# A change to a kernel

A Trainium2 kernel in Tile. Each change is traced through the code before it is run; then its result is given, and at the end why.

## The kernel

This version passes the check below. Lines that stand in the diff are not repeated here, as marked.

~~~python
from contextlib import ExitStack
import concourse.bass as bass
import concourse.tile as tile
from concourse import mybir
from concourse.masks import make_identity
from concourse._compat import with_exitstack
F32 = mybir.dt.float32
BF16 = mybir.dt.bfloat16
AF = mybir.ActivationFunctionType
ALU = mybir.AluOpType
AX = mybir.AxisListType
P = 128
T = 512
NST = 16
NTAP = 4
RANK = 8
GROUP = 16
HEAD = 64
@with_exitstack
def kernel_body(
    ctx: ExitStack,
    tc: tile.TileContext,
    x: bass.AP,
    norm_g: bass.AP,
    norm_b: bass.AP,
    in_w: bass.AP,
    conv_w: bass.AP,
    conv_b: bass.AP,
    xp_w: bass.AP,
    dt_w: bass.AP,
    dt_b: bass.AP,
    a_log: bass.AP,
    d_par: bass.AP,
    op_w: bass.AP,
    proj_w: bass.AP,
    proj_b: bass.AP,
    skip: bass.AP,
    wqk: bass.AP,
    wv: bass.AP,
    b_qkv: bass.AP,
    w_out: bass.AP,
    b_out: bass.AP,
    out: bass.AP,
):
    nc = tc.nc
    B, C, L = x.shape
    NC = C // P
    NT = L // T
    DI = conv_b.shape[0]
    NH = DI // P
    SUB = T // P
    LANE = 32
    CUT = T - T // 4
    BLK = 32
    KS = P // BLK
    NQ = NST // KS
    NJ = P // BLK
    const = ctx.enter_context(tc.tile_pool(name="const", bufs=1))
    small = ctx.enter_context(tc.tile_pool(name="small", bufs=2))
    wk = ctx.enter_context(tc.tile_pool(name="wk", bufs=2))
    LEAD = 2
    dram = ctx.enter_context(tc.tile_pool(name="dram", bufs=2, space=bass.MemoryType.DRAM))
    ps_y = ctx.enter_context(tc.tile_pool(name="ps_y", bufs=1, space=bass.MemoryType.PSUM))
# ... lines 64 to 87 stand in the diff
        out=grp, in_=grp, compare_op=ALU.is_ge, fill=0.0, base=0,
        pattern=[[-GROUP, P // GROUP], [0, GROUP]], channel_multiplier=1,
    )
    nc.gpsimd.affine_select(
        out=grp, in_=grp, compare_op=ALU.is_ge, fill=0.0, base=GROUP - 1,
        pattern=[[GROUP, P // GROUP], [0, GROUP]], channel_multiplier=-1,
    )
    grp = grp.rearrange("p g i -> p (g i)")
    sel = const.tile([P, NQ, KS, BLK], BF16, tag="sel", name="sel")
    nc.vector.memset(sel, 0.0)
    for i in range(1, 4):
        r = slice(i * LANE, (i + 1) * LANE)
        nc.vector.tensor_copy(
            sel[r].rearrange("p q k i -> p (q k) i"),
            ident[r, i * LANE : i * LANE + NST].unsqueeze(2).to_broadcast([LANE, NST, BLK]),
        )
    sel = sel.rearrange("p q k i -> p q (k i)")
    minus = const.tile([P, P], BF16, tag="minus", name="minus")
    nc.vector.memset(minus, 0.0)
    nc.vector.tensor_scalar(minus[2 * LANE :, :], ident[2 * LANE :, :], -1.0, None, ALU.mult)
    fold = const.tile([P, BLK], F32, tag="fold", name="fold")
    for k in range(KS):
        r = slice(k * BLK, (k + 1) * BLK)
        nc.vector.tensor_copy(fold[r, :], ident[r, r])
    eps = const.tile([P, 1], F32, tag="eps", name="eps")
    nc.vector.memset(eps, 1e-5)
    mhalf = const.tile([P, NC], F32, tag="mhalf", name="mhalf")
    nc.vector.memset(mhalf, -0.5)
    def column(v, n, name):
        t = const.tile([P, n], F32, tag=name, name=name)
        nc.scalar.dma_start(t, v.rearrange("(c p) -> p c", p=P))
        return t
    def rows(v, t, queue=nc.scalar):
        queue.dma_start(t, v.rearrange("(c p) f -> p c f", p=P))
        return t
    def const_rows(v, name):
        return rows(v, const.tile([P, v.shape[0] // P, v.shape[1]], F32, tag=name, name=name))
    w_cv = const.tile([P, NTAP, DI], F32, tag="w_cv", name="w_cv")
    w_x = wk.tile([P, DI], F32, tag="bx", name="w_x", bufs=3)
    nc.scalar.dma_start(w_x, in_w[:, 0:DI])
    conv_bc = wk.tile([P, NTAP, DI], F32, tag="h", name="conv_bc", bufs=2)
    nc.scalar.dma_start(conv_bc, conv_w.partition_broadcast(P))
    nc.vector.tensor_tensor(w_cv, conv_bc, w_x.unsqueeze(1).to_broadcast([P, NTAP, DI]), ALU.mult)
    w_z = const.tile([P, DI], F32, tag="w_z", name="w_z")
    nc.scalar.dma_start(w_z, in_w[:, DI : 2 * DI])
    cb = column(conv_b, NH, "cb")
    w_xp = const.tile([P, NH, P], F32, tag="w_xp", name="w_xp")
    nc.vector.memset(w_xp, 0.0)
    for i in range(1, 4):
        nc.scalar.dma_start(
            w_xp[:, :, i * LANE : i * LANE + NST],
            xp_w[:, RANK + NST : RANK + 2 * NST].rearrange("(c p) f -> p c f", p=P),
        )
    nc.scalar.dma_start(
# ... lines 142 to 149 stand in the diff
    for e in range(NH):
        nc.vector.tensor_scalar(dg[:, e, :], ident, dpar[:, e : e + 1], None, ALU.mult)
    g_sb = column(norm_g, NC, "g_sb")
    b_sb = column(norm_b, NC, "b_sb")
    a_sb = rows(a_log, wk.tile([P, NH, NST], F32, tag="sq", name="a_sb", bufs=4))
    w_op = const_rows(op_w, "w_op")
    sk = const.tile([P, 1], F32, tag="sk", name="sk")
    nc.scalar.dma_start(sk, skip.partition_broadcast(P))
    w_pr = const_rows(proj_w, "w_pr")
    pb = column(proj_b, NC, "pb")
    w_qk = const_rows(wqk, "w_qk")
    bqk = const.tile([P, 2 * C], BF16, tag="bqk", name="bqk")
    b_all = wk.tile([P, 2 * C], F32, tag="bx", name="b_all", bufs=3)
    nc.scalar.dma_start(b_all, b_qkv[0 : 2 * C].partition_broadcast(P))
    bv = column(b_qkv[2 * C : 3 * C], NC, "bv")
    bo = column(b_out, NC, "bo")
    nc.vector.tensor_copy(bqk, b_all)
    for i in (2, 3):
        r = slice(i * LANE, P)
        nc.vector.tensor_tensor(b_all[r, :], b_all[r, :], bqk[r, :], ALU.subtract)
        nc.vector.tensor_copy(bqk[r, :], b_all[r, :])
    a_k = wk.tile([P, NH, KS, NQ], F32, tag="sq", name="a_k", bufs=4)
    nc.scalar.activation(a_k, a_sb.rearrange("p e (q k) -> p e k q", k=KS), AF.Exp)
    nc.vector.tensor_scalar(a_k, a_k, -1.0, None, ALU.mult)
    a_t = const.tile([P, NH, NJ, NQ], F32, tag="a_t", name="a_t")
    for k in range(KS):
        for j in range(NJ):
            nc.sync.dma_start(
                a_t[k * BLK : (k + 1) * BLK, :, j, :], a_k[j * BLK : (j + 1) * BLK, :, k, :]
            )
    for o in range(NC):
        pw = work_bank(f"pw_{o}")
        for c in range(NC):
            mm(
                pw[:, 0:1], w_pr[:, c, o * P : (o + 1) * P], b_sb[:, c : c + 1],
                start=(c == 0), stop=(c == NC - 1),
            )
        nc.vector.tensor_tensor(pb[:, o : o + 1], pb[:, o : o + 1], pw[:, 0:1], ALU.add)
    for c in range(NC):
        nc.vector.tensor_scalar(w_pr[:, c, :], w_pr[:, c, :], g_sb[:, c : c + 1], None, ALU.mult)
    def stats_tile(name):
        return small.tile([P, NC, NT, 6], F32, tag="stats", name=name)
    def stats_end(stats, name):
        mv = small.tile([P, NC, 2], F32, tag="mv", name=f"mv_{name}")
        for c in range(NC):
            nc.vector.bn_aggr(mv[:, c, :], stats[:, c, :, :].rearrange("p t s -> p (t s)"))
        cm = small.tile([P, NC], F32, tag="cm", name=f"cm_{name}")
        nc.vector.tensor_copy(cm, mv[:, :, 0])
        pm = work_bank(f"pm_{name}")
        mm(pm[:, 0:NC], grp, cm, start=True, stop=True)
        gm = small.tile([P, NC], F32, tag="gm", name=f"gm_{name}")
        nc.vector.tensor_copy(gm, pm[:, 0:NC])
        dev = small.tile([P, NC], F32, tag="dev", name=f"dev_{name}")
        nc.vector.tensor_tensor(dev, cm, gm, ALU.subtract)
        nc.vector.tensor_tensor(dev, dev, dev, ALU.mult)
        nc.vector.tensor_tensor(dev, dev, mv[:, :, 1], ALU.add)
        pv = work_bank(f"pv_{name}")
# ... lines 207 to 212 stand in the diff
        nc.vector.tensor_scalar(ngm, gm, -1.0, None, ALU.mult)
        nc.vector.tensor_tensor(off, ngm, gr, ALU.mult)
        return gr, off, ngm
    def group_norm(dst, xt, norm):
        gr, off, _ = norm
        for c in range(NC):
            nc.scalar.activation(
# ... lines 220 to 253 stand in the diff
                nc.scalar.activation(
                    v[:, c, :], v[:, c, :], AF.Identity,
# ... lines 256 to 266 stand in the diff
            nc.gpsimd.tensor_copy(xn[:, :, 0 : NTAP - 1], prev_pad)
        yield from group_norm(body, body, norm)
        yield from layer_norm(body, f"a_{b}_{t}", True)
        nc.gpsimd.tensor_copy(pad, xn[:, :, T : T + NTAP - 1])
# ... lines 271 to 327 stand in the diff
        d_rows = dram.tile([P, NH, T], F32, tag=f"d_rows{v}", name=f"d_rows{v}_{nm}")
        nc.sync.dma_start(d_rows, f["both"][:, v])
        f["d_rows", v] = d_rows
    def spread(f, e, nm):
        d = wk.tile([P, 2, NJ, T], F32, tag="d_all", name=f"d_all_{nm}_{e}")
        for v in range(2):
            src = f["d_rows", v].rearrange("(j i) e t -> i e j t", i=BLK)[:, e]
            for k in range(KS):
                nc.sync.dma_start(d[k * BLK : (k + 1) * BLK, v], src)
        f["d_all", e] = d
    def mixers(f, nm):
        pd = work_bank(f"pd_{nm}")
        for e in range(NH):
# ... lines 341 to 357 stand in the diff
    BEHIND = [s + 1 for s in AWAY]
    def place(g):
        n, r = divmod(g, SLOTS)
# ... lines 361 to 384 stand in the diff
        dAs[k] = ps_d.tile([P, T], F32, tag="dA", name=f"dA_{k}")
        nc.scalar.activation(
            dAs[k], fs[n]["d_all", e][:, 0, j, :], AF.Exp, scale=a_t[:, e, j, q : q + 1]
        )
    def drive(g):
        n, e, q, jj = place(g)
        bxs[g] = wk.tile([P, 2, T], F32, tag="bx", name=f"bx_{g}", bufs=3)
        nc.gpsimd.tensor_tensor(
            bxs[g], fs[n]["d_all", e][:, 1, jj * 2 : jj * 2 + 2, :], bc(b_all[g // JJ], 2), ALU.mult
        )
    def slot(g, last, after):
        n, e, q, jj = place(g)
        b, t, c = steps[n]
        if g + 2 < last:
            drive(g + 2)
        if jj == 0:
# ... lines 401 to 406 stand in the diff
            nc.vector.tensor_tensor_scan(
                h[:, j, :], dAs.pop(2 * g + i), bxs[g][:, i, :],
                0.0 if t == 0 else st[:, c, e, q, j : j + 1], ALU.mult, ALU.add,
            )
            if 2 * g + i + LEAD < 2 * last:
                decay(2 * g + i + LEAD)
            if i == 0 and g and (g - 1) % SLOTS not in BEHIND:
                product(g - 1, last)
        del bxs[g]
        if jj == JJ - 1:
            nc.gpsimd.tensor_copy(st[:, c, e, q, :], h[:, :, T - 1])
            nc.gpsimd.tensor_tensor(
                h[:, :, CUT:], h[:, :, CUT:], bc(c_sb.pop(g // JJ), NJ), ALU.mult
            )
        if g % SLOTS in BEHIND:
            product(g, last)
        after()
    def product(g, last):
# ... lines 425 to 432 stand in the diff
            fold_states(g)
    def fold_states(g):
        n, e, q, _ = place(g)
        if q == 0:
            ys[n, e] = ps_y.tile([P, T], F32, tag="y", name=f"y_{n}_{e}")
            mm(ys[n, e], dg[:, e, :], fs[n]["xz"][:, 0, e, :], start=True, stop=False)
        h = hs.pop(g // JJ)
# ... lines 440 to 453 stand in the diff
            mm(f["po"], w_op[:, e, :], f["xz"][:, 1, e, :], start=(e == 0), stop=(e == NH - 1))
# ... lines 455 to 485 stand in the diff
                        start=True, stop=False,
                    )
                    for c in range(NC):
                        mm(
# ... lines 490 to 549 stand in the diff
                    pm[:, 0:1], m2[:, p, o * P : (o + 1) * P], bv[:, p : p + 1],
                    start=(p == 0), stop=False,
                )
            for m in range(NC):
                mm(
# ... lines 555 to 581 stand in the diff
    fs = [{} for _ in steps]
    xn, pads = {}, {}
    norms, stats1, x1s = {}, {}, {}
    st = const.tile([P, NC, NH, NQ, NJ], F32, tag="st", name="st")
    def run(pieces):
        for _ in pieces:
            pass
    def input_norm(b):
        stats = stats_tile(f"st0_{b}")
        yield from stats0(stats, b)
        norms[b] = stats_end(stats, f"a{b}")
        yield
    def tile_norm(b, t):
        xn[b, t] = wk.tile([P, NC, NTAP - 1 + T], F32, tag="xn", name=f"xn_{b}_{t}", bufs=3)
        pads[b, t] = small.tile([P, NC, NTAP - 1], F32, tag="pad", name=f"pad_{b}_{t}")
        yield from normed(
            xn[b, t], pads[b, t], pads[b, t - 1] if t else None, b, t, norms[b]
        )
    def leave(b, t):
        if t == 0:
            stats1[b] = stats_tile(f"st1_{b}")
            x1s[b] = [
                dram.tile([P, NC, T], F32, tag="x1", name=f"x1_{b}_{i}", bufs=3 * NT)
                for i in range(NT)
            ]
        ym = xn[b, t][:, :, NTAP - 1 : NTAP - 1 + T]
        yield from projected(ym, stats1[b], x1s[b][t], b, t)
        if t == NT - 1:
            yield
            norms[b, 1] = stats_end(stats1[b], f"b{b}")
            add_to(rest, attention(b, x1s[b], norms[b, 1]))
            yield
    def step_inputs(n):
        b, t, c = steps[n]
# ... lines 616 to 631 stand in the diff
    run(tile_norm(0, 0))
    for n in range(2):
        run(step_inputs(n))
        silu(n)
    run(mixers(fs[0], names[0]))
    time_banks(fs[0], names[0])
    time_steps(fs[0], names[0])
    for v in range(2):
        to_rows(fs[0], v, names[0])
    spread(fs[0], 0, names[0])
    run(mixers(fs[1], names[1]))
# ... lines 643 to 655 stand in the diff
            nxt = fs[n + 1] if n + 1 < N else None
# ... lines 657 to 725 stand in the diff
    with_skip(fs[N - 1], xn[B - 1, NT - 1], NC - 1)
    add_to(late, leave(B - 1, NT - 1))
    while late or rest:
        one(late) or one(rest)
def kernel(**inputs):
    import numpy as _np
    import concourse.bacc as _bacc
    import concourse.tile as _tile
    from concourse import mybir as _mybir
    from concourse.bass_utils import run_bass_kernel_spmd as _run
    a = {k: _np.asarray(v) for k, v in inputs.items()}
    x = a["x"]
    n_b, n_c, hh, ww = x.shape
    l0 = {k[8:]: v for k, v in a.items() if k.startswith("L0_conv_")}
    l1 = {k[8:]: v for k, v in a.items() if k.startswith("L1_conv_")}
    heads = n_c // HEAD
    laid = {
        "x": x.reshape(n_b, n_c, hh * ww),
        "norm_g": l0["norm_g"],
        "norm_b": l0["norm_b"],
        "in_w": l0["in_proj_w"].T,
        "conv_w": l0["conv_w"].T,
        "conv_b": l0["conv_b"],
        "xp_w": l0["x_proj_w"].T,
        "dt_w": l0["dt_proj_w"].T,
        "dt_b": l0["dt_proj_b"],
        "a_log": l0["A_log"],
        "d_par": l0["D_param"],
        "op_w": l0["out_proj_w"].T,
        "proj_w": l0["proj_w"].T,
        "proj_b": l0["proj_b"],
        "skip": l0["skip_scale"],
        "wqk": l1["w_qkv"][: 2 * n_c].T,
        "wv": l1["w_qkv"][2 * n_c :],
        "b_qkv": l1["b_qkv"],
        "w_out": l1["w_out"].reshape(n_c, HEAD, heads).transpose(2, 1, 0).reshape(n_c, n_c),
        "b_out": l1["b_out"],
    }
    nc = _bacc.Bacc("TRN2", target_bir_lowering=False, num_devices=1)
    arrays, args = {}, []
    for name, v in laid.items():
        v = _np.ascontiguousarray(v)
        arrays[f"in_{name}_dram"] = v
        args.append(
            nc.dram_tensor(f"in_{name}_dram", v.shape, _mybir.dt.from_np(v.dtype), kind="ExternalInput").ap()
        )
    args.append(
        nc.dram_tensor("out_0_dram", (n_b, n_c, hh * ww), _mybir.dt.from_np(_np.dtype("float32")), kind="ExternalOutput").ap()
    )
    with _tile.TileContext(nc) as tc:
        kernel_body(tc, *args)
    r = _run(nc, [arrays], core_ids=[0])
    return r.results[0]["out_0_dram"].reshape(n_b, n_c, hh, ww)
~~~

## The check

Each version is built for the chip and then run in the instruction-level simulator with its race detector on. The run must end, and the outputs must be finite and agree with the reference within bounds. A version can fail by a data race, a semaphore race, a deadlock, NaN or inf, wrong values, a read of memory that it has not written, or a refusal by the build. The simulator fills memory that was never written with NaN and refuses most reads of bytes that still belong to an earlier tile. Tile gives a tile its slot at its first write; tiles of one tag take their slots in the order in which the code first writes them, while other ready work may be reordered; a deadlock over slots is found when the kernel is built.

## Change 1, to the kernel above

~~~diff
--- before.py
+++ after.py
@@ -64,24 +64,59 @@
     ps_c = ctx.enter_context(tc.tile_pool(name="ps_c", bufs=1, space=bass.MemoryType.PSUM))
     ps_d = ctx.enter_context(tc.tile_pool(name="ps_d", bufs=LEAD, space=bass.MemoryType.PSUM))
     ps_w = ctx.enter_context(tc.tile_pool(name="ps_w", bufs=4, space=bass.MemoryType.PSUM))
+    BANKS = 4
+    held, now, due = [0], [None], []
     def work_bank(name):
+        held[0] += 1
         return ps_w.tile([P, T], F32, tag="w", name=name)
+    def free(n=1):
+        held[0] -= n
+    def later(n, what):
+        done = []
+        def both():
+            what()
+            done.append(True)
+        if now[0] is None:
+            both()
+        else:
+            due.append((now[0] + n, both))
+        return done
+    def until(*done):
+        while not all(done):
+            yield "wait"
+    def pause(n):
+        return until(later(n, lambda: None))
+    def room():
+        while now[0] is not None and held[0] >= limit[0]:
+            yield "wait"
+    limit, norming = [BANKS], []
     def cols(v, b):
         return v[b].rearrange("(c p) l -> p c l", p=P)
-    def mm(out_, lhsT, rhs, **how):
-        work["mm"] += (0.25 if rhs.dtype == BF16 else 1.0) * rhs.shape[-1] / T
+    def mm(out_, lhsT, rhs, abreast=1, **how):
+        work["mm"] += (0.25 if rhs.dtype == BF16 else 1.0) * rhs.shape[-1] / T / abreast
         nc.tensor.matmul(out_, lhsT, rhs, **how)
     work = {"mm": 0.0}
     def load(src, name):
-        xt = wk.tile([P, NC, T], F32, tag="x", name=name, bufs=3)
+        while now[0] is not None and held_x[0] >= TILES:
+            yield "wait"
+        held_x[0] += 1
+        xt = wk.tile([P, NC, T], F32, tag="x", name=name, bufs=TILES)
         nc.sync.dma_start(xt, src)
         return xt
+    TILES = 3
+    held_x = [0]
+    def free_x():
+        held_x[0] -= 1
     def load_x(b, t, why):
         return load(cols(x, b)[:, :, t * T : (t + 1) * T], f"x{why}_{b}_{t}")
     ident = const.tile([P, P], F32, tag="ident", name="ident")
     make_identity(nc, ident)
-    ones_c = const.tile([P, P], F32, tag="ones_c", name="ones_c")
-    nc.vector.memset(ones_c, 1.0 / C)
+    ones = const.tile([P, LANE], F32, tag="ones", name="ones")
+    nc.vector.memset(ones, 1.0)
+    mean = const.tile([P, 1], F32, tag="mean", name="mean")
+    nc.vector.memset(mean, 0.0)
+    for i in range(NC):
+        nc.vector.memset(mean[i * LANE : i * LANE + 1, :], 1.0 / C)
     grp = const.tile([P, P // GROUP, GROUP], F32, tag="grp", name="grp")
     nc.gpsimd.memset(grp, 1.0 / GROUP)
     nc.gpsimd.affine_select(
@@ -142,8 +177,14 @@
         w_xp[:, :, 0 : RANK + NST],
         xp_w[:, 0 : RANK + NST].rearrange("(c p) f -> p c f", p=P),
     )
-    w_dt = const.tile([RANK, DI], F32, tag="w_dt", name="w_dt")
-    nc.scalar.dma_start(w_dt, dt_w)
+    nc.scalar.dma_start(
+        w_xp[:, :, LANE + NST : LANE + NST + RANK], xp_w[:, 0:RANK].rearrange("(c p) f -> p c f", p=P)
+    )
+    w_dt = const.tile([NH * LANE, P], F32, tag="w_dt", name="w_dt")
+    nc.vector.memset(w_dt, 0.0)
+    for e in range(NH):
+        r = e * (LANE + NST)
+        nc.scalar.dma_start(w_dt[r : r + RANK, :], dt_w[:, e * P : (e + 1) * P])
     dtb = column(dt_b, NH, "dtb")
     dpar = column(d_par, NH, "dpar")
     dg = const.tile([P, NH, P], F32, tag="dg", name="dg")
@@ -207,6 +248,7 @@
         mm(pv[:, 0:NC], grp, dev, start=True, stop=True)
         gr = small.tile([P, NC], F32, tag="gr", name=f"gr_{name}", bufs=4)
         nc.vector.tensor_scalar(gr, pv[:, 0:NC], 1e-5, None, ALU.add)
+        free(2)
         nc.gpsimd.tensor_tensor(gr, gr, mhalf, ALU.pow)
         off = small.tile([P, NC], F32, tag="off", name=f"off_{name}", bufs=4)
         ngm = small.tile([P, NC], F32, tag="ngm", name=f"ngm_{name}", bufs=4)
@@ -220,34 +262,58 @@
                 dst[:, c, :], xt[:, c, :], AF.Identity,
                 bias=off[:, c : c + 1], scale=gr[:, c : c + 1],
             )
-            if c % 2:
-                yield
+            if c == 1:
+                yield "free"
+        yield
     def bc(v, n):
         return v.unsqueeze(1).to_broadcast([P, n, v.shape[-1]])
     def layer_norm(v, name, gained):
-        mu = work_bank(f"mu_{name}")
-        for c in range(NC):
-            mm(mu, ones_c, v[:, c, :], start=(c == 0), stop=(c == NC - 1))
-            if c % 2:
-                yield
+        def means(parts, what, when):
+            yield from room()
+            sums = work_bank(f"{what}_sums_{name}")
+            for c in range(NC):
+                mm(
+                    sums[c * LANE : (c + 1) * LANE, :], ones, parts[c],
+                    start=True, stop=True, abreast=NC,
+                )
+            got = wk.tile([P, T], F32, tag="sq", name=f"{what}_got_{name}", bufs=4)
+            def take():
+                nc.scalar.copy(got, sums)
+                free()
+            copied = later(2, take)
+            yield
+            yield from until(copied)
+            yield when
+            yield from room()
+            bank = work_bank(f"{what}_{name}")
+            mm(bank, mean.to_broadcast([P, P]), got, start=True, stop=True)
+            return bank
+        while norming:
+            yield "wait"
+        norming.append(name)
+        mu = yield from means([v[:, c, :] for c in range(NC)], "mu", "one ahead")
         yield "wide"
         nc.vector.tensor_tensor(v, v, bc(mu, NC), ALU.subtract)
+        free()
+        yield "free"
+        sqs = []
+        for c in range(NC):
+            sqs.append(wk.tile([P, T], F32, tag="sq", name=f"sq_{name}_{c}", bufs=4))
+            nc.scalar.activation(sqs[c], v[:, c, :], AF.Square)
+            if c == 1:
+                yield "free"
+        var = yield from means(sqs, "var", "two ahead")
+        rs = wk.tile([P, T], F32, tag="sq", name=f"rs_{name}", bufs=4)
+        def root():
+            nc.scalar.activation(rs, var, AF.Ln, bias=eps)
+            nc.scalar.activation(var, rs, AF.Exp, scale=-0.5)
+        rooted = later(2, root)
         yield
-        var = work_bank(f"var_{name}")
-        sqs = []
-        for c in range(NC + 2):
-            if c < NC:
-                sqs.append(wk.tile([P, T], F32, tag="sq", name=f"sq_{name}_{c}", bufs=4))
-                nc.scalar.activation(sqs[c], v[:, c, :], AF.Square)
-            if c >= 2:
-                mm(var, ones_c, sqs[c - 2], start=(c == 2), stop=(c == NC + 1))
-            if c % 2:
-                yield
-        rs = wk.tile([P, T], F32, tag="sq", name=f"rs_{name}", bufs=4)
-        nc.scalar.activation(rs, var, AF.Ln, bias=eps)
-        nc.scalar.activation(var, rs, AF.Exp, scale=-0.5)
+        yield from until(rooted)
         yield "wide"
         nc.vector.tensor_tensor(v, v, bc(var, NC), ALU.mult)
+        free()
+        norming.clear()
         yield
         if gained:
             for c in range(NC):
@@ -256,11 +322,11 @@
                     bias=b_sb[:, c : c + 1], scale=g_sb[:, c : c + 1],
                 )
                 if c % 2:
-                    yield
+                    yield "free"
     def normed(xn, pad, prev_pad, b, t, norm):
         body = xn[:, :, NTAP - 1 : NTAP - 1 + T]
         nc.sync.dma_start(body, cols(x, b)[:, :, t * T : (t + 1) * T])
-        yield
+        yield "free"
         if prev_pad is None:
             nc.gpsimd.memset(xn[:, :, 0 : NTAP - 1], 0.0)
         else:
@@ -271,57 +337,69 @@
     def projected(ym, stats, x1, b, t):
         nm = f"{b}_{t}"
         yield from layer_norm(ym, f"b_{nm}", False)
-        xt = load_x(b, t, "r")
-        pp = [None] * NC
-        def take(o):
+        xt = yield from load_x(b, t, "r")
+        taken = []
+        def take(o, pp):
             nc.vector.scalar_tensor_tensor(
-                xt[:, o, :], pp[o], pb[:, o : o + 1], xt[:, o, :], ALU.add, ALU.add
+                xt[:, o, :], pp, pb[:, o : o + 1], xt[:, o, :], ALU.add, ALU.add
             )
             nc.vector.bn_stats(stats[:, o, t, :], xt[:, o, :])
+            free()
         for o in range(NC):
-            pp[o] = work_bank(f"pp_{nm}_{o}")
+            yield from room()
+            pp = work_bank(f"pp_{nm}_{o}")
             for c in range(NC):
                 mm(
-                    pp[o], w_pr[:, c, o * P : (o + 1) * P], ym[:, c, :],
+                    pp, w_pr[:, c, o * P : (o + 1) * P], ym[:, c, :],
                     start=(c == 0), stop=(c == NC - 1),
                 )
-                if c == NC - 1 and o:
-                    take(o - 1)
-                if c % 2:
-                    yield
-        yield
-        take(NC - 1)
+                if c == 1:
+                    yield "more"
+            taken.append(later(2, lambda o=o, pp=pp: take(o, pp)))
+            yield
+        yield from until(*taken)
         nc.sync.dma_start(x1, xt)
+        later(2, free_x)
     def inputs(f, xn, c, nm):
         xz = f["xz"] = wk.tile([P, 2, NH, T], F32, tag="xz", name=f"xz_{nm}", bufs=3)
         pc = [None] * NH
-        for e in range(NH):
-            pc[e] = work_bank(f"pc_{nm}_{e}")
-            for k in range(NTAP):
+        def taps(e, ks):
+            for k in ks:
                 mm(
                     pc[e], w_cv[:, k, e * P : (e + 1) * P], xn[:, c, k : k + T],
                     start=(k == 0), stop=(k == NTAP - 1),
                 )
-            yield
+        def take(e):
             nc.scalar.activation(xz[:, 0, e, :], pc[e], AF.Identity, bias=cb[:, e : e + 1])
-        pz = [None] * NH
+            free()
         for e in range(NH):
-            pz[e] = work_bank(f"pz_{nm}_{e}")
+            pc[e] = work_bank(f"pc_{nm}_{e}")
+            taps(e, range(NTAP // 2))
+            yield
+            taps(e, range(NTAP // 2, NTAP))
+            later(2, lambda e=e: take(e))
+            yield
+        for e in range(NH):
+            pz = work_bank(f"pz_{nm}_{e}")
             mm(
-                pz[e], w_z[:, e * P : (e + 1) * P], xn[:, c, NTAP - 1 : NTAP - 1 + T],
+                pz, w_z[:, e * P : (e + 1) * P], xn[:, c, NTAP - 1 : NTAP - 1 + T],
                 start=True, stop=True,
             )
-            yield
-            nc.scalar.copy(xz[:, 1, e, :], pz[e])
+            def take_z(e=e, pz=pz):
+                nc.scalar.copy(xz[:, 1, e, :], pz)
+                free()
+            later(2, take_z)
     def time_banks(f, nm):
         f["pt"] = [work_bank(f"pt_{nm}_{e}") for e in range(NH)]
         for e in range(NH):
-            mm(f["pt"][e], w_dt[:, e * P : (e + 1) * P], f["dtr"][0:RANK, :], start=True, stop=True)
+            r = slice(e * LANE, (e + 1) * LANE)
+            mm(f["pt"][e], w_dt[r, :], f["dtr"][r, :], start=True, stop=True, abreast=NH)
     def time_steps(f, nm):
         for e in range(NH):
             nc.scalar.activation(
                 f["both"][:, 0, e, :], f["pt"][e], AF.Softplus, bias=dtb[:, e : e + 1]
             )
+        free(NH)
     def to_rows(f, v, nm):
         if v:
             nc.gpsimd.tensor_tensor(f["both"][:, 1], f["both"][:, 0], f["xz"][:, 0], ALU.mult)
@@ -341,17 +419,22 @@
             mm(pd, w_xp[:, e, :], f["xz"][:, 0, e, :], start=(e == 0), stop=(e == NH - 1))
         yield
         f["both"] = wk.tile([P, 2, NH, T], F32, tag="dt", name=f"dt_{nm}", bufs=1)
-        dtr = f["dtr"] = f["both"][0 : RANK + NST, 1, NH - 1, :]
-        nc.scalar.copy(dtr, pd[0 : RANK + NST, :])
+        dtr = f["dtr"] = f["both"][0 : 2 * LANE, 1, NH - 1, :]
+        nc.scalar.copy(dtr, pd[0 : 2 * LANE, :])
         b_rows = f["b_rows"] = dram.tile([NST, T], F32, tag="b_rows", name=f"b_rows_{nm}", bufs=3)
-        nc.sync.dma_start(b_rows, dtr[RANK:, :])
-        parts = f["parts"] = wk.tile([P, T], BF16, tag="parts", name=f"parts_{nm}", bufs=3)
+        nc.sync.dma_start(b_rows, dtr[RANK : RANK + NST, :])
+        c_rows = f["c_rows"] = dram.tile(
+            [NST, T - CUT], F32, tag="c_rows", name=f"c_rows_{nm}", bufs=3
+        )
+        nc.sync.dma_start(c_rows, dtr[LANE : LANE + NST, CUT:])
+        parts = f["parts"] = wk.tile([P, T], BF16, tag="parts", name=f"parts_{nm}", bufs=2)
         nc.scalar.copy(parts, pd)
         for i in (2, 3):
             yield
             mm(pd, minus, parts, start=False, stop=True, skip_group_check=True)
             yield
             nc.scalar.copy(parts[i * LANE :, :], pd[i * LANE :, :])
+        free()
     JJ = NJ // 2
     SLOTS = NH * NQ * JJ
     AWAY = (2, 10)
@@ -361,24 +444,24 @@
         e, r = divmod(r, NQ * JJ)
         return n, e, *divmod(r, JJ)
     b_all, c_all, c_sb, dAs, bxs, hs, ys = {}, {}, {}, {}, {}, {}, {}
+    def for_states(dst, rows_, q):
+        for k in range(KS):
+            nc.sync.dma_start(
+                dst[k * BLK : (k + 1) * BLK, :], rows_[q * KS + k, :].partition_broadcast(BLK)
+            )
     def b_row(g):
         n, e, q, _ = place(g)
-        got = wk.tile([P, T], F32, tag="b_all", name=f"b_all_{g}", bufs=3)
-        for k in range(KS):
-            nc.sync.dma_start(
-                got[k * BLK : (k + 1) * BLK, :],
-                fs[n]["b_rows"][q * KS + k, :].partition_broadcast(BLK),
-            )
-        b_all[g // JJ] = got
+        b_all[g // JJ] = wk.tile([P, T], F32, tag="b_all", name=f"b_all_{g}", bufs=3)
+        for_states(b_all[g // JJ], fs[n]["b_rows"], q)
+    def c_tail(g):
+        n, e, q, _ = place(g)
+        c_sb[g // JJ] = wk.tile([P, T - CUT], F32, tag="c_sb", name=f"c_sb_{g}", bufs=2)
+        for_states(c_sb[g // JJ], fs[n]["c_rows"], q)
     def c_row(g):
         n, e, q, _ = place(g)
         got = ps_c.tile([P, T], F32, tag="c", name=f"c_all_{g}")
         mm(got, sel[:, q, :], fs[n]["parts"], start=True, stop=True)
         c_all[g // JJ] = got
-    def c_copy(g):
-        got = wk.tile([P, T - CUT], F32, tag="c_sb", name=f"c_sb_{g}")
-        nc.scalar.copy(got, c_all[g // JJ][:, CUT:])
-        c_sb[g // JJ] = got
     def decay(k):
         n, e, q, jj = place(k // 2)
         j = jj * 2 + k % 2
@@ -401,6 +484,8 @@
             if g + 3 * JJ < last:
                 b_row(g + 3 * JJ)
             hs[g // JJ] = wk.tile([P, NJ, T], F32, tag="h", name=f"h_{g}", bufs=2)
+        elif g + 1 < last:
+            c_tail(g + 1)
         h = hs[g // JJ]
         for i in range(2):
             j = jj * 2 + i
@@ -425,8 +510,6 @@
         _, _, _, jj = place(g)
         own = hs[g // JJ][:, jj * 2 : jj * 2 + 2, :CUT]
         nc.vector.tensor_tensor(own, own, bc(c_all[g // JJ][:, :CUT], 2), ALU.mult)
-        if jj == 0:
-            c_copy(g)
         if jj == JJ - 1:
             if g + 1 < last:
                 c_row(g + 1)
@@ -440,14 +523,14 @@
         for j in range(NJ):
             mm(
                 ys[n, e][j * BLK : (j + 1) * BLK, :], fold, h[:, j, :],
-                start=False, stop=(q == NQ - 1),
-            )
-        work["mm"] -= 2
+                start=False, stop=(q == NQ - 1), abreast=NJ,
+            )
     def take_y(f, n, e):
-        f["y", e] = wk.tile([P, T], F32, tag="sq", name=f"y_sb_{n}_{e}", bufs=4)
-        nc.scalar.copy(f["y", e], ys.pop((n, e)))
+        nc.scalar.copy(f["xz"][:, 0, e, :], ys.pop((n, e)))
     def gate(f, e):
-        nc.gpsimd.tensor_tensor(f["xz"][:, 1, e, :], f["xz"][:, 1, e, :], f["y", e], ALU.mult)
+        nc.gpsimd.tensor_tensor(
+            f["xz"][:, 1, e, :], f["xz"][:, 1, e, :], f["xz"][:, 0, e, :], ALU.mult
+        )
     def out_proj(f, nm):
         f["po"] = work_bank(f"po_{nm}")
         for e in range(NH):
@@ -455,31 +538,41 @@
     def with_skip(f, xn, c):
         v = xn[:, c, NTAP - 1 : NTAP - 1 + T]
         nc.vector.scalar_tensor_tensor(v, v, sk, f["po"], ALU.mult, ALU.add)
+        free()
     def stats0(stats, b):
         for t in range(NT):
-            xt = load_x(b, t, "s")
+            xt = yield from load_x(b, t, "s")
             yield
             for c in range(NC):
                 nc.vector.bn_stats(stats[:, c, t, :], xt[:, c, :])
+                if c == NC - 1:
+                    later(1, free_x)
                 if c % 2:
                     yield
     def attention(b, x1s, norm):
         both = wk.tile([P, NC, C], F32, tag="m3", name=f"kq_{b}", bufs=1)
-        kq = both[:, 0, :].rearrange("p (c d) -> p c d", c=NC)
+        kq = both[:, 0, 0 : C // 2].rearrange("p (c d) -> p c d", c=NC)
         qk = both[:, 1:3, :].rearrange("p j c -> p (j c)")
-        pk = None
-        def add(first):
+        def relu(j, pq):
+            nc.scalar.activation(qk[:, j * C : (j + 1) * C], pq, AF.Relu)
+            free()
+        def add(pk, first):
             if first:
                 nc.vector.tensor_copy(kq, pk)
             else:
                 nc.vector.tensor_tensor(kq, pk, kq, ALU.add)
+            free()
         for t in range(NT):
-            gn = load(x1s[t], f"xa_{b}_{t}")
-            yield
+            gn = yield from load(x1s[t], f"xa_{b}_{t}")
+            yield
+            yield from pause(2)
+            yield "free"
             yield from group_norm(gn, gn, norm)
             for u in range(SUB):
                 nm = f"{b}_{t}_{u}"
+                ready = []
                 for j in range(2):
+                    yield from room()
                     pq = work_bank(f"pq_{nm}_{j}")
                     mm(
                         pq, sel[:, 0, 0:1].to_broadcast([P, P]), bqk[:, j * C : (j + 1) * C],
@@ -490,60 +583,77 @@
                             pq, gn[:, c, u * P : (u + 1) * P], w_qk[:, c, j * C : (j + 1) * C],
                             start=False, stop=(c == NC - 1),
                         )
-                        if c == 1 and j == 0 and pk is not None:
-                            add(t == 0 and u == 1)
-                        if c % 2:
-                            yield
-                    nc.scalar.activation(qk[:, j * C : (j + 1) * C], pq, AF.Relu)
+                        if c == 1:
+                            yield "more"
+                    ready.append(later(2, lambda j=j, pq=pq: relu(j, pq)))
+                    yield
+                yield from until(*ready)
+                yield from room()
+                pk = work_bank(f"pk_{nm}")[:, 0 : C // 2].rearrange("p (c d) -> p c d", c=NC)
+                for p in range(NC):
+                    for i in range(P // HEAD):
+                        r = slice(p * P + i * HEAD, p * P + (i + 1) * HEAD)
+                        mm(
+                            pk[i * HEAD : (i + 1) * HEAD, p, :], qk[:, r], qk[:, C:][:, r],
+                            start=(p == 0), stop=(p == NC - 1), skip_group_check=True,
+                        )
+                if u == SUB - 1:
+                    later(1, free_x)
+                added = later(2, lambda pk=pk, first=(t + u == 0): add(pk, first))
                 yield
-                pk = work_bank(f"pk_{nm}").rearrange("p (c d) -> p c d", c=NC)
-                for p in range(NC):
-                    mm(
-                        pk[:, p, :], qk[:, p * P : (p + 1) * P],
-                        qk[:, C + p * P : C + (p + 1) * P],
-                        start=(p == 0), stop=(p == NC - 1), skip_group_check=True,
-                    )
-                yield
-        yield
-        add(False)
-        w_o = rows(w_out, wk.tile([P, NC, C], F32, tag="x", name=f"w_o_{b}", bufs=3), nc.sync)
-        w_v = rows(wv, wk.tile([P, NC, C], F32, tag="x", name=f"w_v_{b}", bufs=3), nc.sync)
-        kqn = wk.tile([P, NC, P], F32, tag="sq", name=f"kqn_{b}", bufs=4)
+        yield from until(added)
+        m2 = yield from load(w_out.rearrange("(c p) f -> p c f", p=P), f"w_o_{b}")
+        w_v = yield from load(wv.rearrange("(c p) f -> p c f", p=P), f"w_v_{b}")
+        kqn = wk.tile([P, NC, P], F32, tag="res", name=f"kqn_{b}", bufs=1)
         nc.gpsimd.memset(kqn, 0.0)
         nrm = small.tile([P, NC], F32, tag="nrm", name=f"nrm_{b}")
-        for i in range(P // HEAD):
-            r = slice(i * HEAD, (i + 1) * HEAD)
-            nc.vector.tensor_reduce(nrm[r, :], kq[r, :, r], AX.X, ALU.add)
+        nc.vector.tensor_reduce(nrm, kq, AX.X, ALU.add)
         nc.vector.tensor_scalar(nrm, nrm, 1e-6, None, ALU.add)
         nc.vector.reciprocal(nrm, nrm)
         for i in range(P // HEAD):
             r = slice(i * HEAD, (i + 1) * HEAD)
             nc.vector.tensor_tensor(
-                kqn[r, :, r], kq[r, :, r],
+                kqn[r, :, r], kq[r, :, :],
                 nrm[r, :].unsqueeze(2).to_broadcast([HEAD, NC, HEAD]), ALU.mult,
             )
         yield
-        m2 = wk.tile([P, NC, C], F32, tag="x", name=f"m2_{b}", bufs=3)
+        taken = []
+        def take2(p, pm):
+            nc.scalar.copy(m2[:, p, :], pm)
+            free()
         for p in range(NC):
+            yield from room()
             pm = work_bank(f"pm2_{b}_{p}")
-            mm(pm, kqn[:, p, :], w_o[:, p, :], start=True, stop=True)
-            yield
-            nc.scalar.copy(m2[:, p, :], pm)
-        yield
+            mm(pm, kqn[:, p, :], m2[:, p, :], start=True, stop=True)
+            taken.append(later(2, lambda p=p, pm=pm: take2(p, pm)))
+            yield
+        yield from until(*taken)
         gr, _, ngm = norm
         m3 = wk.tile([P, NC, C], F32, tag="m3", name=f"m3_{b}", bufs=1)
+        taken = []
+        def take3(m, pm):
+            nc.scalar.activation(m3[:, m, :], pm, AF.Copy, scale=gr[:, m : m + 1])
+            free()
         for m in range(NC):
+            yield from room()
             pm = work_bank(f"pm3_{b}_{m}")
             for p in range(NC):
                 mm(
                     pm, w_v[:, p, m * P : (m + 1) * P], m2[:, p, :],
                     start=(p == 0), stop=(p == NC - 1),
                 )
-                if p % 2:
-                    yield
-            nc.scalar.activation(m3[:, m, :], pm, AF.Copy, scale=gr[:, m : m + 1])
+                if p == 1:
+                    yield "more"
+            taken.append(later(2, lambda m=m, pm=pm: take3(m, pm)))
+            yield
+        yield from until(*taken)
         ob = small.tile([P, NC], F32, tag="ob", name=f"ob_{b}")
+        taken = []
+        def offset(o, pm):
+            nc.vector.tensor_tensor(ob[:, o : o + 1], pm[:, 0:1], bo[:, o : o + 1], ALU.add)
+            free()
         for o in range(NC):
+            yield from room()
             pm = work_bank(f"pob_{b}_{o}")
             for p in range(NC):
                 mm(
@@ -555,27 +665,37 @@
                     pm[:, 0:1], m3[:, m, o * P : (o + 1) * P], ngm[:, m : m + 1],
                     start=False, stop=(m == NC - 1),
                 )
-            yield
-            yield
-            nc.vector.tensor_tensor(ob[:, o : o + 1], pm[:, 0:1], bo[:, o : o + 1], ALU.add)
+            taken.append(later(2, lambda o=o, pm=pm: offset(o, pm)))
+            yield
+        yield from until(*taken)
+        free_x()
+        free_x()
         for o in range(NC):
             r = slice(o * P, (o + 1) * P)
             nc.vector.tensor_tensor(m3[:, o, r], m3[:, o, r], ident, ALU.add)
+        def store(t, o, pp):
+            res = wk.tile([P, T], F32, tag="res", name=f"res_{b}_{t}_{o}", bufs=1)
+            nc.scalar.activation(res, pp, AF.Identity, bias=ob[:, o : o + 1])
+            nc.sync.dma_start(cols(out, b)[:, o, t * T : (t + 1) * T], res)
+            free()
         for t in range(NT):
-            x1 = load(x1s[t], f"xb_{b}_{t}")
-            yield
+            x1 = yield from load(x1s[t], f"xb_{b}_{t}")
+            yield
+            yield from pause(2)
             for o in range(NC):
+                yield from room()
                 pp = work_bank(f"pr_{b}_{t}_{o}")
                 for m in range(NC):
                     mm(
                         pp, m3[:, m, o * P : (o + 1) * P], x1[:, m, :],
                         start=(m == 0), stop=(m == NC - 1),
                     )
-                    if m % 2:
-                        yield
-                res = wk.tile([P, T], F32, tag="sq", name=f"res_{b}_{t}_{o}", bufs=4)
-                nc.scalar.activation(res, pp, AF.Identity, bias=ob[:, o : o + 1])
-                nc.sync.dma_start(cols(out, b)[:, o, t * T : (t + 1) * T], res)
+                    if m == 1:
+                        yield "more"
+                if o == NC - 1:
+                    later(1, free_x)
+                later(2, lambda t=t, o=o, pp=pp: store(t, o, pp))
+                yield
     steps = [(b, t, c) for b in range(B) for t in range(NT) for c in range(NC)]
     N = len(steps)
     names = [f"{b}_{t}_{c}" for b, t, c in steps]
@@ -616,16 +736,17 @@
         return inputs(fs[n], xn[b, t], c, names[n])
     def silu(n):
         nc.scalar.activation(fs[n]["xz"], fs[n]["xz"], AF.Silu)
-    late, rest, light = [], [], []
+    ahead, late, rest, light = [], [], [], []
     def add_to(queue, pieces):
         queue.append([pieces, None])
-    def one(queue, wide=True):
+    ANYWHERE = ("wide", "one ahead", "two ahead")
+    def one(queue, may=ANYWHERE):
         while queue:
-            if queue[0][1] and not wide:
+            if queue[0][1] not in (None, "wait", "more", "free") and queue[0][1] not in may:
                 return False
             queue[0][1] = next(queue[0][0], queue)
             if queue[0][1] is not queue:
-                return True
+                return queue[0][1] != "wait"
             queue.pop(0)
         return False
     run(input_norm(0))
@@ -643,13 +764,14 @@
     nc.scalar.preload_act_table_set("natural_log_exp_and_others")
     for g in range(0, 3 * JJ, JJ):
         b_row(g)
+    c_tail(0)
     c_row(0)
     for g in range(2):
         drive(g)
     for k in range(LEAD):
         decay(k)
     with tc.manual_schedule():
-        credit, mix = 0.0, iter(())
+        credit, mix, held[0], held_x[0] = 0.0, iter(()), 0, 0
         for n, (b, t, c) in enumerate(steps):
             f, nm = fs[n], names[n]
             before = fs[n - 1] if n else None
@@ -657,69 +779,77 @@
             front = step_inputs(n + 2) if n + 2 < N else iter(())
             last_mix, mix = mix, mixers(fs[n + 2], names[n + 2]) if n + 2 < N else iter(())
             if c == 0 and (t + 1 < NT or b + 1 < B):
-                add_to(late, tile_norm(b, t + 1) if t + 1 < NT else tile_norm(b + 1, 0))
+                add_to(ahead, tile_norm(b, t + 1) if t + 1 < NT else tile_norm(b + 1, 0))
             if c == 0 and t == 0 and b + 1 < B:
                 add_to(light, input_norm(b + 1))
-            if c == 2:
-                while late and (b, t + 1) in xn and late[0][0].__name__ == "tile_norm":
-                    one(late)
+            assert c != 2 or not ahead
             for s in range(SLOTS):
                 def after():
                     nonlocal credit
                     start = work["mm"]
+                    now[0] = n * SLOTS + s
+                    for what in [w for at, w in due if at <= now[0]]:
+                        what()
+                    due[:] = [d for d in due if d[0] > now[0]]
                     if s == 0 and before is not None:
                         take_y(before, n - 1, 1)
                     if s == SLOTS // 2:
                         take_y(f, n, 0)
+                    if s < 3:
+                        next(last_mix, None)
                     if s == 1:
                         spread(f, 1, nm)
                         if before is not None:
                             gate(before, 1)
                         if nxt is not None:
                             time_banks(nxt, names[n + 1])
-                    if s == 2:
+                    if s == 2 and nxt is not None:
+                        nc.scalar.preload_act_table_set("softplus")
+                        time_steps(nxt, names[n + 1])
+                        nc.scalar.preload_act_table_set("natural_log_exp_and_others")
+                    if s in (2, 4, 5, 6, 7):
+                        next(front, None)
+                    if s == 3 and nxt is not None:
+                        to_rows(nxt, 0, names[n + 1])
+                        to_rows(nxt, 1, names[n + 1])
+                    if s == 3 and before is not None:
+                        out_proj(before, names[n - 1])
+                    if s == 9:
+                        gate(f, 0)
                         if nxt is not None:
-                            nc.scalar.preload_act_table_set("softplus")
-                            time_steps(nxt, names[n + 1])
-                            nc.scalar.preload_act_table_set("natural_log_exp_and_others")
-                        if before is not None:
-                            out_proj(before, names[n - 1])
-                    if s == 0:
-                        next(last_mix, None)
-                    if s == 10 and before is not None:
+                            spread(nxt, 0, names[n + 1])
+                    if s == 5 and before is not None:
                         pb_, pt_, pc_ = steps[n - 1]
                         with_skip(before, xn[pb_, pt_], pc_)
                         if pc_ == NC - 1:
                             add_to(late, leave(pb_, pt_))
-                    if s == 3:
-                        if nxt is not None:
-                            to_rows(nxt, 0, names[n + 1])
-                            to_rows(nxt, 1, names[n + 1])
-                    if 3 <= s < 8:
-                        next(front, None)
                     if s == 10 and n + 2 < N:
                         silu(n + 2)
                         nc.scalar.preload_act_table_set("natural_log_exp_and_others")
-                    if s == 9:
-                        gate(f, 0)
-                        if nxt is not None:
-                            spread(nxt, 0, names[n + 1])
-                    if s >= 11:
+                    if s >= 13:
                         next(mix, None)
-                    if s in AWAY:
-                        if not (late and late[0][1] and one(late)):
-                            one(light)
-                        credit = 0.0
-                        return
-                    credit = min(credit + 3.2 - (work["mm"] - start), 3.2)
-                    for queue in (late, rest):
-                        if credit > 0:
+                    may = [
+                        what for k, what in ((0, "wide"), (1, "one ahead"), (2, "two ahead"))
+                        if any(a - 2 * k <= s <= a - k for a in AWAY) or (k == 2 and s >= SLOTS - 2)
+                    ]
+                    if s in AWAY and not any(q and q[0][1] == "wide" for q in (ahead, late)):
+                        one(light)
+                    limit[0] = 2 if s in (SLOTS - 1, 0, 5, 6) else BANKS - 1
+                    credit = min(credit + 2.8 - (work["mm"] - start), 2.8)
+                    busy = False
+                    for queue in (ahead, late, rest):
+                        kind = queue[0][1] if queue else None
+                        if queue is ahead or kind == "free" or credit > 0 or kind == "more" and not busy:
                             start = work["mm"]
-                            one(queue, wide=False)
+                            one(queue, ANYWHERE if queue is ahead and (c, s) > (1, 4) else may)
                             credit -= work["mm"] - start
+                            busy = busy or work["mm"] - start > 1
                 slot(n * SLOTS + s, N * SLOTS, after)
             fs[n - 1].clear() if n else None
         product(N * SLOTS - 1, N * SLOTS)
+        now[0] = None
+        for _, what in due:
+            what()
     take_y(fs[N - 1], N - 1, 1)
     gate(fs[N - 1], 1)
     out_proj(fs[N - 1], names[N - 1])
~~~

### Trace

1. Hunks in order.
- Head: counters `held`, `held_x`; `due`, `later`, `until`, `room`; `load` becomes a generator. `ones_c` gives way to `ones` [128,32] and `mean` [128,1].
- Setup: `w_xp` gains dt columns 48:56; `w_dt` becomes [64,128].
- `layer_norm`: four 32-row sums in one bank, copy to "sq", second matmul.
- `projected`, `inputs`: evacuations deferred; `time_banks` uses two row tiles.
- `mixers`: `dtr` of 64 rows, new DRAM `c_rows`, "parts" 3 to 2 buffers.
- `c_copy` becomes `c_tail` (DMA); `take_y` writes into `xz[:,0]`.
- Attention: packed `pk`/`kq`, in-place `m2`, new tag "res" with one buffer.
- Driver: queue `ahead`, new slot positions, bank limits.

2. Sizes. `wk.tile([P, NC, C]..., tag="x")` beside `[P, NC, T]`, and the 512 in the kernel name, give C=512 and NC=4. NQ=4, NJ=4, JJ=2. Use of e=0 and e=1 with `AWAY = (2, 10)` gives NH=2 and SLOTS=16.

3. Do the time-step rows line up? `w_xp` columns are dt 0:8, B 8:24, zero 24:32, C 32:48, dt 48:56, zero 56:64. `w_dt` is zeroed, then filled at rows 0:8 and 48:56. `r = slice(e * LANE, (e + 1) * LANE)` takes 0:32 and 32:64, and each nonzero block meets dt. Both operands start at 0 or 32. The two row tiles write `pt[0]` and `pt[1]`, separate PSUM tiles, so the row-tile bank hazard in the Trainium skill's PSUM page does not arise. `sel` is zero on rows 48:64, so the new dt rows in `parts` add nothing to C.

4. `means`: `sums[c*32:(c+1)*32]`, each with `start=True`. The PSUM page gives zero regions per bank and 32-partition quadrant, and lets column tiles share a bank on disjoint partitions. All 128 rows of `sums` are written before `nc.scalar.copy(got, sums)`, so `got` holds no NaN. `mean` is 1/512 on rows 0, 32, 64, 96 and zero elsewhere; the product is the channel mean on every row.

5. The "sq" order is got, four squares, got, rs in four slots. The fourth square waits for the mu matmul, the second got for the first square's matmul. All are earlier in code. `norming` keeps a second norm out until `norming.clear()`.

6. Are two `parts` buffers enough? `next(mix)` runs at s=13, 14, 15, then `last_mix` at 0, 1, 2. The second piece, at s=14, writes the parts of n+2 over those of n. The last reader for n is `c_row` for slot 14, called by `product(13)` inside slot 14 at i=0, before `after()`. It fits exactly.

7. `c_tail(g + 1)` runs in jj=1 slots and `c_tail(0)` before the loop. The current `c_sb` is popped at jj=1 and its successor fills the other buffer. `c_rows` is a DRAM tile like `b_rows`, is written from fp32 rows 32:48 before `to_rows` overwrites `both[:,1]`, and is indexed q*4+k like `sel`.

8. `xz` has three buffers, so n+2 takes the slot of n-1. Front pieces run at s=2, 4, 5, 6, 7; the first write is `take(0)`, due at s=6. `out_proj(before)` reads at s=3, which closes it. The remaining takes fall at s=8 and 9, ahead of `silu(n + 2)` at 10. `take_y` overwrites `xz[:,0,e]` only after the scan input, the `dg` matmul and `to_rows` have read it.

9. Can "w" need a fifth bank? At s=1 `pd` holds one and `time_banks` adds two. At s=15 and 0 the limit is 2. Bad case: a late `pp` and a rest `pq` both half done at s=14, with `pd` making three. At s=15 `pp` finishes, due s=1; `pq` finishes at s=0, due s=2. At s=1 `due` runs first and frees `pp`, leaving 2, then 4. With a waiting var bank, the third holder is completed at s=15, since a single matmul does not set `busy`, and is freed at s=1. At s=7, pc1 plus two pz plus one other is 4, since the limit at 5 and 6 is 2. `stats_end` bypasses `room`; its `pv` can reuse `pm`, and the light call at s=2 starts from about 2. A late call meeting 4 held banks is not excluded for many batches, though for the first batch `rest` is empty and `ahead` is done.

10. Does `ahead` end before c=2? Trial with little contention: sums at s=3, mu bank at 8, wide at 10, squares 11 to 12, var bank at 15 or by s=2 of c=1, root two slots later, wide by about (1,5), where `ANYWHERE` applies, then gains by about s=9. The assertion holds there. The late norm follows and ends near (2,2), with projection inside c=2 or 3, so the three "xn" slots turn over.

11. Attention: `pk[i*64:(i+1)*64, p, :]` starts at p=0 for each half, clearing quadrants 0-1, then 2-3. Later p use disjoint columns whose bits are clear, so they overwrite. `kq` [128,4,64] holds the former diagonal blocks, and `nrm` reduces those. `m2[:, p, :]` is read by its matmul before `take2(p)` overwrites it. Two `free_x()` return `m2` and `w_v`.

12. SBUF in bytes. `wk`: 24576+24720+8192+12288+16384+24576+8192+32768+6144+1024+2048+8192+2048 = 171152. `const` is about 38912 with small tiles at 32 bytes. `small` is about 896 plus 192·NT; the input length is not printed. NT=8 gives about 212496 against the about 208 KiB that the SBUF page leaves. The change itself adds only about 160: +2048 "res", -1024 parts, -512 `w_dt`, -352 ones. It is tight but fits.

13. Tail: `now[0] = None`, then every `due` entry runs, so no `until` waits for ever; `room` and `load` pass freely. Late drains before rest, with at most three "x" tiles live.

14. Weighed: no printed line gives wrong values, an unwritten read or an unordered access. The riskiest new access is the `parts` reuse at s=14, closed by `product(g - 1, last)` preceding `after()`. Residual risk is a bank or queue deadlock, or the assertion, on a schedule not walked. The forecast is a pass.

Verdict before the run: it passes the check (chance of passing: 73 in 100).

### Result

The version passed the check. It also gave the right result on a Trainium2 chip.

## Why change 1 passed

A near version deadlocked:

~~~text
DeadlockException: Deadlock detected!
Tile m2_0_22189 (needed by I-22228, InstTensorCopy from kernel.py::611) is waiting for a slot of tag 'x' of pool 'wk' (bufs=3); all of that tag's slots are held by w_o_0_22162, w_v_0_22164, xr_1_5_22157.
Tile bx_947_22279 (needed by I-22280, InstTensorTensor from kernel.py::467) is waiting for a slot of tag 'bx' of pool 'wk' (bufs=3); all of that tag's slots are held by bx_944_22206, bx_945_22242, bx_946_22256.
If the tiles on a line above must be live at the same time, raise bufs= for their tag or give some of them another tag.
  line 890, in kernel: with _tile.TileContext(nc) as tc:
~~~

From that version to this one (the hunks that bear on the fault; 7 others are left out):

~~~diff
--- before.py
+++ after.py
@@ -98,7 +98,14 @@
     work = {"mm": 0.0}
     def load(src, name):
-        xt = wk.tile([P, NC, T], F32, tag="x", name=name, bufs=3)
+        while now[0] is not None and held_x[0] >= TILES:
+            yield "wait"
+        held_x[0] += 1
+        xt = wk.tile([P, NC, T], F32, tag="x", name=name, bufs=TILES)
         nc.sync.dma_start(xt, src)
         return xt
+    TILES = 3
+    held_x = [0]
+    def free_x():
+        held_x[0] -= 1
     def load_x(b, t, why):
         return load(cols(x, b)[:, :, t * T : (t + 1) * T], f"x{why}_{b}_{t}")
@@ -331,5 +338,5 @@
         nm = f"{b}_{t}"
         yield from layer_norm(ym, f"b_{nm}", False)
-        xt = load_x(b, t, "r")
+        xt = yield from load_x(b, t, "r")
         taken = []
         def take(o, pp):
@@ -353,4 +360,5 @@
         yield from until(*taken)
         nc.sync.dma_start(x1, xt)
+        later(2, free_x)
     def inputs(f, xn, c, nm):
         xz = f["xz"] = wk.tile([P, 2, NH, T], F32, tag="xz", name=f"xz_{nm}", bufs=3)
@@ -588,9 +598,11 @@
                             start=(p == 0), stop=(p == NC - 1), skip_group_check=True,
                         )
+                if u == SUB - 1:
+                    later(1, free_x)
                 added = later(2, lambda pk=pk, first=(t + u == 0): add(pk, first))
                 yield
         yield from until(added)
-        w_o = rows(w_out, wk.tile([P, NC, C], F32, tag="x", name=f"w_o_{b}", bufs=3), nc.sync)
-        w_v = rows(wv, wk.tile([P, NC, C], F32, tag="x", name=f"w_v_{b}", bufs=3), nc.sync)
+        m2 = yield from load(w_out.rearrange("(c p) f -> p c f", p=P), f"w_o_{b}")
+        w_v = yield from load(wv.rearrange("(c p) f -> p c f", p=P), f"w_v_{b}")
         kqn = wk.tile([P, NC, P], F32, tag="res", name=f"kqn_{b}", bufs=1)
         nc.gpsimd.memset(kqn, 0.0)
@@ -606,5 +618,4 @@
             )
         yield
-        m2 = wk.tile([P, NC, C], F32, tag="x", name=f"m2_{b}", bufs=3)
         taken = []
         def take2(p, pm):
@@ -614,5 +625,5 @@
             yield from room()
             pm = work_bank(f"pm2_{b}_{p}")
-            mm(pm, kqn[:, p, :], w_o[:, p, :], start=True, stop=True)
+            mm(pm, kqn[:, p, :], m2[:, p, :], start=True, stop=True)
             taken.append(later(2, lambda p=p, pm=pm: take2(p, pm)))
             yield
@@ -658,4 +669,6 @@
             yield
         yield from until(*taken)
+        free_x()
+        free_x()
         for o in range(NC):
             r = slice(o * P, (o + 1) * P)
~~~

The weakest place is tag "x", with three slots. In `attention`, `w_o` and `w_v` take two. The near version allocated `m2` as another "x" tile while both were still to be read.

Its message shows the result: `m2_0` waits while `w_o_0`, `w_v_0` and `xr_1_5` hold all three. The projection's `xr_1_5` cannot leave until its later evacuations and store are done. Likely those sit behind the blocked `m2` copy, because `decay` runs on the same engine and the scans need it. The `bx_947` line is likely a consequence. No program was built, so nothing reached a chip.

The passing version loads `w_out` straight into `m2`. `mm(pm, kqn[:, p, :], m2[:, p, :], ...)` reads a block before `take2` overwrites it, so attention needs two slots there. `while now[0] is not None and held_x[0] >= TILES` delays a load that finds three tiles held, and `free_x` returns each one. Attention's two plus one projection tile make three.

The kernel before the change has the same four claimants and no counter; likely only the piece order kept them apart. The rule, from message and code: under a manual schedule, at a tile's first write with all slots of its tag held, one holder must be able to leave without work that sits behind that write.

The trace in hindsight. Step 12 leaves out a little padding. Steps 11 and 13 came nearest: 11 shows the in-place `m2` safe in value and both `free_x()` calls, 13 counts three "x" tiles, but only for the tail. The load gate inside the loop, where the near version deadlocked, was never walked; step 14 put `parts` first and left a "bank or queue deadlock" open. The pass settles that doubt, the assertion of step 10 and the space total. Recounted as listed: `wk` 171152, total 212496 at NT=8, growth 160. Step 12 pads the small tiles to 32 bytes but not the three 8240-byte "xn" tiles; padded, they add 48, giving `wk` 171200 and a total of 212544, which still fits. Step 12 assumes NT, which is not printed; `xr_1_5` fits it. Step 8 rests on printed code, since the diff's context shows that `step_inputs` returns `inputs(...)`; step 9 rests partly on a guess about late `stats_end` calls.

To carry over. When interleaved generators share a pool tag under a manual schedule, add up the tiles that each can hold at once, and check that the holder blocking a first write can leave without instructions issued after that write.
